# A change to a kernel

A Trainium2 kernel in raw Bass for eight cores. Each change is traced through the code before it is run; then its result is given, and at the end why.

## The inputs

From the reference program:

~~~python
kernel_name = 'mk_seq_postln_d1_jaxref_2048_ff2b0a'
def setup_inputs(seed: int = 0):
    np.random.seed(seed)
    _w = jnp.asarray
    def _L0_attn_setup():
        import jax, jax.numpy as jnp
        import numpy as np
        H = 16
        KVH = 4
        D = 128
        HID = 2048
        EPS = 1e-06
        GROUPS = H // KVH
        def elu_plus_one(x):
            return jax.nn.elu(x) + 1.0
        def _repeat_kv(x, b, s):
            x = x.reshape(b, s, KVH, 1, D)
            x = jnp.broadcast_to(x, (b, s, KVH, GROUPS, D))
            return x.reshape(b, s, H * D)
        def _split_heads(x, b, s, nh):
            return x.reshape(b, s, nh, D).transpose(0, 2, 1, 3)
        key = jax.random.key(seed)
        ks = jax.random.split(key, 8)
        s = 0.02
        return {'hidden_states': jax.random.normal(ks[0], (2, 4096, HID), jnp.float32), 'Wq': jax.random.normal(ks[1], (H * D, HID), jnp.float32) * s, 'bq': jnp.zeros((H * D,), jnp.float32), 'Wk': jax.random.normal(ks[2], (KVH * D, HID), jnp.float32) * s, 'bk': jnp.zeros((KVH * D,), jnp.float32), 'Wv': jax.random.normal(ks[3], (KVH * D, HID), jnp.float32) * s, 'bv': jnp.zeros((KVH * D,), jnp.float32), 'Wo': jax.random.normal(ks[4], (HID, H * D), jnp.float32) * s}
    _L0_attn_in = _L0_attn_setup()
    def _L0_ffn_setup():
        import jax, jax.numpy as jnp
        import numpy as np
        D_MODEL = 2048
        D_FF = 8192
        def absmean_quant(w):
            scale = jnp.mean(jnp.abs(w))
            mask = (jnp.abs(w) >= scale * 0.7).astype(w.dtype)
            return jnp.sign(w) * mask
        key = jax.random.key(seed)
        k_x, k_w1, k_w2 = jax.random.split(key, 3)
        x = jax.random.normal(k_x, (4, 4096, D_MODEL), dtype=jnp.float32)
        w1 = jax.random.normal(k_w1, (D_FF, D_MODEL), dtype=jnp.float32)
        b1 = jnp.zeros((D_FF,), dtype=jnp.float32)
        w2 = jax.random.normal(k_w2, (D_MODEL, D_FF), dtype=jnp.float32)
        b2 = jnp.zeros((D_MODEL,), dtype=jnp.float32)
        return {'x': x, 'w1': w1, 'b1': b1, 'w2': w2, 'b2': b2}
    _L0_ffn_in = _L0_ffn_setup()
    _d = {
        "L0_attn_hidden_states": _L0_attn_in["hidden_states"],
        "L0_attn_Wq": _L0_attn_in["Wq"],
        "L0_attn_bq": _L0_attn_in["bq"],
        "L0_attn_Wk": _L0_attn_in["Wk"],
        "L0_attn_bk": _L0_attn_in["bk"],
        "L0_attn_Wv": _L0_attn_in["Wv"],
        "L0_attn_bv": _L0_attn_in["bv"],
        "L0_attn_Wo": _L0_attn_in["Wo"],
        "L0_ffn_w1": _L0_ffn_in["w1"],
        "L0_ffn_b1": _L0_ffn_in["b1"],
        "L0_ffn_w2": _L0_ffn_in["w2"],
        "L0_ffn_b2": _L0_ffn_in["b2"],
    }
    _x0 = _d["L0_attn_hidden_states"]
    _d["L0_attn_hidden_states"] = jax.random.normal(jax.random.fold_in(jax.random.key(seed), 1), (4, 4096, 2048), dtype=_x0.dtype)
    del _x0
    return _d
~~~

## The kernel

This version passes the check below. Parts that the changes do not touch are left out, as marked.

~~~python
import contextlib
import numpy as np
import concourse.bass as bass
import concourse.mybir as mybir
from concourse.bass_utils import run_bass_kernel_spmd
F32 = mybir.dt.float32
BF16 = mybir.dt.bfloat16
FP8 = mybir.dt.float8e4
AF = mybir.ActivationFunctionType
ALU = mybir.AluOpType
EPS_ATTN = 1e-6
EPS_LN = 1e-5
# ... lines 13 to 16 left out
KB = 1024
NSC = 32
# ... lines 19 to 51 stand in the diff
ITEMS += [(c, g) for c in range(2, NCH) for g in range(4)]
# ... lines 53 to 64 stand in the diff
    es = contextlib.ExitStack()
    def din(name, shape):
        return nc.dram_tensor(name, shape, F32, kind="ExternalInput").ap()
# ... lines 68 to 73 left out
    w1h = din("w1h", [64, 128, 2048])
# ... lines 75 to 77 left out
    bv = din("bv", [128, 512])
    b1 = din("b1", [128, 64])
# ... lines 80 to 88 stand in the diff
    RW = nc.alloc_sbuf_tensor("RW", [128, 16384], BF16)
    MA = nc.alloc_sbuf_tensor("MA", [128, 4096], F32)
    MB = nc.alloc_sbuf_tensor("MB", [128, 4096], F32)
# ... lines 92 to 98 stand in the diff
    ident = nc.alloc_sbuf_tensor("ident", [128, 128], BF16).ap()
    kvsb = nc.alloc_sbuf_tensor("kvsb", [128, 512], BF16).ap()
# ... lines 101 to 103 left out
    b1_sb = nc.alloc_sbuf_tensor("b1_sb", [128, 64], F32).ap()
# ... lines 105 to 111 left out
    c_eps_ln = nc.alloc_sbuf_tensor("c_eps_ln", [128, 1], F32).ap()
    PBt = [nc.alloc_psum_tensor(f"PB{i}", [128, 512], F32) for i in range(8)]
    PB = [t.ap() for t in PBt]
# ... lines 115 to 119 left out
    def x_quarter(blk, q):
        base = r3 if blk < 4 else r1
# ... lines 122 to 127 left out
    def stage(j):
        return maf[:, j * 2048:(j + 1) * 2048] if j < 2 else mbf[:, 0:2048]
# ... lines 130 to 163 left out
    def wo_sb(ic, g):
        base, o = (rw, 0) if g < 2 else (r1, 0)
        o += ic * 1024 + (g % 2) * 512
        return base[:, o:o + 512]
    def wo_pair(half, pr):
        base, o = (rw, 0) if half == 0 else (r1, 0)
        return base[:, o + pr * 2048: o + (pr + 1) * 2048]
# ... lines 171 to 174 left out
    x1bf = mbb[:, 6144:8192]
    def w1q_sb(k):
        return mc8[:, (k % 4) * 2048:(k % 4 + 1) * 2048]
    def zt(i):
        return mcf[:, 2048 + (i % 2) * 512: 2048 + (i % 2 + 1) * 512]
    def w2q_sb(s, g, q):
# ... lines 181 to 200 stand in the diff
    def st_all(c):
        return stats[:, (c % 8) * 24:(c % 8 + 1) * 24]
    def sem(name):
        return es.enter_context(nc.semaphore(name))
    def sems(name, n):
        return [sem(f"{name}{i}") for i in range(n)]
    d_bq, d_b1, d_bk, d_bv, d_b2 = [sem(n) for n in ("d_bq", "d_b1", "d_bk", "d_bv", "d_b2")]
    d_wk, d_wv, d_x0 = sems("d_wk", 4), sems("d_wv", 4), sems("d_x0_", 4)
    d_x = sems("d_x", 8)
    d_st = sems("d_st", 3)
    d_h = sems("d_h", 3)
# ... lines 212 to 236 stand in the diff
    N_ST = [sum(w_slot(b) == j for b in range(NW_FULL)) for j in range(3)]
    def w_tile(i):
        return w1h[i] if i < 64 else w2h[(i - 64) // 16, (i - 64) % 16]
    def w_half(u):
        return w_tile(NW_FULL + u // 2)[:, (u % 2) * 1024:(u % 2 + 1) * 1024]
# ... lines 242 to 247 left out
    def sync_program(e):
        e.dma_start(out=bk1bc, in_=bk).then_inc(d_bk, 16)
        e.dma_start(out=bvbc, in_=bv).then_inc(d_bv, 16)
# ... lines 251 to 256 stand in the diff
            e.dma_start(out=stage(w_slot(i)), in_=w_tile(i)).then_inc(d_st[w_slot(i)], 16)
        for i in range(NW_ATT):
            load_w(i)
        e.wait_ge(t_q, 61)
        e.dma_start(out=yslot(0), in_=xres[0]).then_inc(d_yi[0], 16)
        e.dma_start(out=yslot(1), in_=xres[1]).then_inc(d_yi[1], 16)
        load_w(NW_ATT)
        load_w(NW_ATT + 1)
# ... lines 265 to 280 stand in the diff
            elif u == 2:
                e.wait_ge(t_tr, 2 * NCH)
# ... lines 283 to 301 stand in the diff
                e.wait_ge(a_abs, NW_ALL)
# ... lines 303 to 337 stand in the diff
        for q in range(4):
            e.dma_start(out=rw[:, q * 2048:(q + 1) * 2048], in_=wkh[q]).then_inc(d_wk[q], 16)
            e.dma_start(out=x_quarter(0, q), in_=xb[0, q]).then_inc(d_x0[q], 16)
        for q in range(4):
            e.dma_start(out=rw[:, 8192 + q * 2048: 8192 + (q + 1) * 2048],
                        in_=wvh[q]).then_inc(d_wv[q], 16)
        e.memset(ident, 1.0).then_inc(p_id)
        e.wait_ge(p_id, 1)
        e.affine_select(ident, ident, pattern=[[-1, 128]], compare_op=ALU.is_equal, fill=0.0,
                        base=0, channel_multiplier=1).then_inc(p_id)
# ... lines 348 to 361 left out
        for pr in range(8):
            if pr % 4 == 0:
                e.wait_ge(t_q, 55 + 3 * (pr // 4))
            e.dma_start(out=wo_pair(1, pr), in_=woh[1, pr]).then_inc(d_wo[1], 16)
        e.wait_ge(d_b2, 16)
        for c in range(NCH):
            e.wait_ge(v_xb, c + 1)
            e.tensor_tensor(yslot(c), yslot(c), b2bc, ALU.add).then_inc(p_b2)
            e.wait_ge(p_b2, c + 1)
            e.dma_start(out=x1s[c], in_=yslot(c)).then_inc(d_x1[c % 3], 16)
# ... lines 372 to 388 stand in the diff
                        in_=w2q_sb(0, g, q)).then_inc(d_w2s[g % 2], 16)
        def store_z(s, g, c):
            i = s * 32 + g * 8 + c
            e.wait_ge(v_z, i + 1)
# ... lines 393 to 428 left out
    def tensor_program(e):
        def kv_products(sc):
            e.wait_ge(v_sk, sc + 1)
            e.wait_ge(v_sv, sc + 1)
            for h in range(4):
                ins = e.matmul(PB[4 + h][:, 0:129], sk_sb(sc)[:, h * 128:(h + 1) * 128],
# ... lines 435 to 437 left out
        for sc in range(NSC):
            blk, cc = sc // 4, sc % 4
# ... lines 440 to 444 left out
            for dc in range(16):
# ... lines 446 to 448 left out
                ins = e.matmul(PB[sc % 2], xs(blk % 4, dc)[:, cc * 128:(cc + 1) * 128], wk_sb(dc),
# ... lines 450 to 455 left out
            for dc in range(16):
                if sc == 0 and dc % 4 == 0:
                    e.wait_ge(d_wv[dc // 4], 16)
                ins = e.matmul(PB[2 + sc % 2], xs(blk % 4, dc)[:, cc * 128:(cc + 1) * 128], wv_sb(dc),
# ... lines 460 to 476 left out
        for n, (ic, t) in enumerate(QORD):
# ... lines 478 to 481 left out
            for dc in range(16):
                ins = e.matmul(PB[n % 3], wq_sb(ic)[:, dc * 128:(dc + 1) * 128], x_own(t, dc),
# ... lines 484 to 487 left out
        def transposes(c):
            e.wait_ge(v_xb, c + 1)
            if c == 0:
                e.wait_ge(a_l, 64)
                e.wait_ge(p_id, 2)
            for half in range(2):
                if c >= 1:
                    e.wait_ge(a_x1T, 2 * c - 1 + half)
                for j in range(8):
                    dc = half * 8 + j
                    ins = e.transpose(PBb[5 + half][:, j * 128:(j + 1) * 128],
                                      x1bf[:, dc * 128:(dc + 1) * 128], ident)
                ins.then_inc(t_tr)
        def threshold(no, bank):
            e.wait_ge(v_thr, N_THR[no] + no + 2)
            e.matmul(PB[bank][:, 0:1], ones, thr[:, 6:7], start=True, stop=True).then_inc(t_thr)
        for i, (c, g) in enumerate(ITEMS):
# ... lines 505 to 509 left out
            else:
                e.wait_ge(v_y, i - 3)
            if i == 4:
                e.wait_ge(d_wo[1], 128)
            if g == 0 and c % 4 == 0:
                e.wait_ge(v_at, QORD.index((15, c // 4)) + 1)
            for ic in range(16):
                ins = e.matmul(PB[WO_BANK[i % 4]], attn_chunk(c, ic), wo_sb(ic, g),
                               start=(ic == 0), stop=(ic == 15))
            ins.then_inc(t_wo)
            if i < 2:
                qkv(62 + i)
# ... lines 522 to 564 stand in the diff
                    for q in range(16):
                        if P == 0:
                            if s == 0:
# ... lines 568 to 589 stand in the diff
            for q in range(16):
                if c == 0 and q % 4 == 0:
# ... lines 592 to 598 stand in the diff
    def vector_program(e):
        e.memset(c_none, -1.0).then_inc(v_init)
# ... lines 601 to 603 left out
        for sc in range(2):
            e.memset(sv_sb(sc), 1.0).then_inc(v_init)
        e.wait_ge(d_bk, 16)
        e.tensor_scalar(bk1bc, bk1bc, 1.0, None, ALU.add).then_inc(v_init)
        e.wait_ge(d_bq, 16)
        e.tensor_scalar(bq1_sb, bq_sb, 1.0, None, ALU.add).then_inc(v_init)
# ... lines 610 to 612 left out
        for sc in range(NSC):
# ... lines 614 to 646 left out
        def make_threshold(no):
            b = N_THR[no] + no
            if no == 0:
                e.wait_ge(a_abs, 64)
                res = wres[:, 0:64]
                e.tensor_scalar(res, wsum[:, 0:64], -K2048, None, ALU.add).then_inc(v_thr)
            else:
                nf = NW_FULL - 64
                res = wres
                e.wait_ge(a_abs, NW_ALL)
                e.tensor_scalar(res[:, 0:nf], wsum[:, 64:NW_FULL], -K2048, None, ALU.add).then_inc(v_thr)
                e.tensor_scalar(res[:, nf:], wsum[:, NW_FULL:], -K2048 / 2, None, ALU.add).then_inc(v_thr)
# ... lines 659 to 665 stand in the diff
            e.wait_ge(v_thr, b + 4)
            e.tensor_scalar(thr[:, 2 * no:2 * no + 1], thr[:, 2 * no + 1:2 * no + 2], -1.0, None,
                            ALU.mult).then_inc(v_thr)
            e.wait_ge(v_thr, b + 5)
        def ternary(dst, src, no, nb, signal):
            if nb >= 1:
                e.wait_ge(*last_tern[0])
            e.tensor_single_scalar(b8t, src, thr[:, 2 * no:2 * no + 1], ALU.is_le,
                                   saturate=False).then_inc(v_b)
            e.wait_ge(v_b, nb + 1)
            e.scalar_tensor_tensor(dst, src, thr[:, 2 * no + 1:2 * no + 2], b8t,
                                   ALU.is_ge, ALU.subtract, saturate=False).then_inc(signal)
# ... lines 678 to 686 stand in the diff
            r = g * 16 + q
            e.wait_ge(d_st[r % 3], w2_load_no(r))
            if g >= 1:
                if q == 0:
                    e.wait_ge(d_w2s[(g - 1) % 2], 256 * ((g - 1) // 2 + 1))
                if q < 15:
# ... lines 693 to 700 stand in the diff
            c, g = ITEMS[j]
            e.wait_ge(v_y, j + 1)
            e.bn_stats(st(c, g), yslot(c)[:, g * 512:(g + 1) * 512]).then_inc(v_bn)
            if j in ENDS:
                e.wait_ge(v_bn, j + 1)
                if c >= 2:
                    e.wait_ge(a_rs, c - 1)
                e.bn_aggr(mv[:, 2 * (c % 2):2 * (c % 2) + 2], st_all(c)).then_inc(v_ag)
        def finish_chunk(c):
            e.wait_ge(a_rs, c + 1)
            e.tensor_scalar(yslot(c), yslot(c), mv[:, 2 * (c % 2):2 * (c % 2) + 1],
                            rstd[:, c % 2:c % 2 + 1], ALU.subtract, ALU.mult).then_inc(v_x1)
# ... lines 713 to 718 left out
        for i, (c, g) in enumerate(ITEMS):
# ... lines 720 to 725 left out
            e.tensor_tensor(y, PB[WO_BANK[i % 4]], y, ALU.add).then_inc(v_y)
# ... lines 727 to 732 left out
            if i == THR1_ITEM - 1:
                make_threshold(0)
            if i in PRE_ITEM:
# ... lines 736 to 746 stand in the diff
            e.wait_ge(t_z, i + 1)
            e.wait_ge(d_zt[i % 2], 16 * (i // 2 + 1))
            e.tensor_tensor(zt(i), PB[F2_BANK[c // 4][c % 4]], zt(i), ALU.add).then_inc(v_z)
            e.wait_ge(v_z, i + 1)
# ... lines 751 to 756 stand in the diff
            tern_w2(0, q)
        for c in range(4):
            evict_z(0, 0, c)
        for g in range(4):
            if g < 3:
                for q in range(12):
                    tern_w2(g + 1, q)
            for c in range(4, 8):
                evict_z(0, g, c)
            if g < 3:
                for q in range(12, 16):
                    tern_w2(g + 1, q)
# ... lines 769 to 771 left out
        e.wait_ge(v_lt, 8)
        e.wait_ge(a_rs2, 1)
        for c in range(8):
# ... lines 775 to 781 stand in the diff
        for c in range(8):
            i = 56 + c
            e.wait_ge(t_z, i + 1)
            e.wait_ge(d_zb[c % 3], 32 * (c // 3 + 1))
            zg = zbuf(c % 3)[:, 1536:2048]
            e.tensor_tensor(zg, PB[F2_BANK[c // 4][c % 4]], zg, ALU.add).then_inc(v_z)
            e.wait_ge(v_z, i + 1)
            e.bn_stats(st(c, 3), zg).then_inc(v_bz)
            e.wait_ge(v_bz, i + 1)
            e.bn_aggr(mv[:, 2 * c:2 * c + 2], st_all(c)).then_inc(v_lt)
            e.wait_ge(v_lt, 8 + c + 1)
# ... lines 793 to 795 left out
    def scalar_program(e):
# ... lines 797 to 800 left out
        def abs_half(u):
            e.wait_ge(d_h[u % 3], 16 * (u // 3 + 1))
            i = NW_FULL + u
            e.activation(stage_half(u), stage_half(u), AF.Abs, accum_out=wsum[:, i:i + 1]).then_inc(a_abs)
        e.wait_ge(v_init, 6)
        for sc in range(NSC):
# ... lines 807 to 835 left out
        def chunk_rstd(c):
# ... lines 837 to 841 left out
            e.activation(lnv[:, c % 2:c % 2 + 1], mv[:, 2 * (c % 2) + 1:2 * (c % 2) + 2], AF.Ln,
                         bias=c_eps_ln).then_inc(a_ls)
# ... lines 844 to 860 left out
        def rstd_all():
            e.wait_ge(v_lt, 8)
            e.wait_ge(v_x1, NCH)
            e.activation(lnv, mv.rearrange("p (c two) -> p c two", two=2)[:, :, 1], AF.Ln,
                         bias=c_eps_ln).then_inc(a_ls2)
            e.wait_ge(a_ls2, 1)
            e.activation(rstd, lnv, AF.Exp, scale=-0.5).then_inc(a_rs2)
        def load_x1r(s, g, c):
            i = s * 32 + g * 8 + c
            if i == 0:
                for j in range(3):
                    e.wait_ge(d_x1[j], 16 * (6 if j == 0 else 5))
                e.wait_ge(v_thr, N_THR[2])
            if i >= 2:
# ... lines 875 to 907 stand in the diff
                            in_=x1s[8 + c, :, 1536:2048]).then_inc(d_zb[c % 3], 16)
        for c in range(8):
            e.wait_ge(v_lt, 8 + c + 1)
            e.wait_ge(v_ln, 8)
            e.activation(lnv[:, c:c + 1], mv[:, 2 * c + 1:2 * c + 2], AF.Ln, bias=c_eps_ln).then_inc(a_ls2)
            e.wait_ge(a_ls2, 2 + c)
            e.activation(rstd[:, c:c + 1], lnv[:, c:c + 1], AF.Exp, scale=-0.5).then_inc(a_rs2)
# ... lines 915 to 929 left out
def kernel(L0_attn_hidden_states, L0_attn_Wq, L0_attn_bq, L0_attn_Wk,
# ... lines 931 to 951 left out
    for c in range(8):
        b, half = c // 2, c % 2
# ... lines 954 to 966 left out
    for c in range(8):
        b, half = c // 2, c % 2
        outp[b, half * 2048:(half + 1) * 2048, :] = res.results[c]["out"]
    return outp
~~~

## The check

Each version is built for the chip and then run in the instruction-level simulator with its race detector on. The run must end, and the outputs must be finite and agree with the reference within bounds. A version can fail by a data race, a semaphore race, a deadlock, NaN or inf, wrong values, a read of memory that it has not written, or a refusal by the build. The simulator fills memory that was never written with NaN and refuses most reads of bytes that still belong to an earlier tile. The race detector takes semaphore waits and drains, with what follows from them, as order. Queue order serves between TensorE's matmuls and transposes, except in the row-tile case below; on another engine it does not order a compute instruction's write after an earlier compute instruction's read, whatever the distance. It also counts as data races, when nothing orders them, two engines on one PSUM bank and 32-partition quadrant, reads included; two matmuls from different row tiles of one tiling mode into one bank and quadrant; and two Pool instructions in which different Q7 cores both read or both write the same 16 partitions, the cores being counted from each operand's start partition. A wait on an engine's compute instruction covers its earlier compute instructions. Most reads of SBUF or PSUM bytes last written under another tensor's name are refused, padding included.

## Change 1, to the kernel above

~~~diff
--- before.py
+++ after.py
@@ -19,33 +19,30 @@
 NCH = 16
 NFC = 64
 W_KV0 = 6
-NW_KV = 32
-NW_Q = 40
-NW_WO = 24
+NW_KV = 22
+NW_Q = 32
+NW_WO = 14
 NW_ATT = NW_KV + NW_Q
 NW_FULL = NW_ATT + NW_WO
-NW_ALL = NW_FULL + 2 * (128 - NW_FULL)
-NW_HALF = NW_ALL - NW_FULL
+NW_HALF = 2 * (128 - NW_FULL)
+NW_ALL = NW_FULL + NW_HALF
 NW_COL2 = NW_ALL - 64
+NU = 64
+NU_CL = 4
+THR2_QUAD = 58
 def w_behind_kv(sc):
-    if sc < W_KV0:
-        return range(0)
-    a = sc - W_KV0 + max(0, sc - 26)
-    return range(a, a + (2 if sc >= 26 else 1))
+    a = sc - W_KV0
+    return range(a, a + 1) if 0 <= a < NW_KV else range(0)
 def w_behind_q(n):
-    a = NW_KV + n // 2 + (n + 1) // 8
-    return range(a, NW_KV + (n + 1) // 2 + (n + 2) // 8)
+    return range(NW_KV + n // 2, NW_KV + (n + 1) // 2)
 def w_behind_wo(i):
-    if i < 40:
-        return range(NW_ATT + (i + 1) // 2, NW_ATT + (i + 2) // 2)
-    a = NW_ATT + 20 + (i - 44) // 6
-    return range(a, a + 1) if i in (44, 50, 56, 62) else range(0)
-def w_behind_f(k):
-    return range(min(NW_HALF, 3 * k // 2), min(NW_HALF, 3 * (k + 1) // 2))
+    a = NW_ATT + i // 3
+    return range(a, a + 1) if i % 3 == 0 and i < 3 * NW_WO else range(0)
+def w_behind_u(u):
+    n = THR2_QUAD - 2
+    return range(NW_HALF * min(u, n) // n, NW_HALF * min(u + 1, n) // n)
 def w_slot(i):
-    if i < NW_ATT:
-        return i % 2
-    return (i - NW_ATT) % 3 if i < NW_ATT + 20 else 2
+    return i % 2 if i < NW_ATT else (i - NW_ATT) % 3
 QORD = [(ic, t) for ic in range(13) for t in range(4)]
 QORD += [(ic, t) for t in range(4) for ic in range(13, 16)]
 ITEMS = [(0, 0), (0, 1), (1, 0), (1, 1), (0, 2), (0, 3), (1, 2), (1, 3)]
@@ -53,12 +50,11 @@
 LAST = {c: ITEMS.index((c, 3)) for c in range(NCH)}
 ENDS = {i: c for c, i in LAST.items()}
 WO_BANK = [7, 1, 2, 0]
-F1_BANK = [(3, 4), (1, 2), (7, 0), (5, 6)]
-F2_BANK = [[3, 4, 1, 2], [7, 0, 5, 6]]
-THR1_ITEM = 10
+CL_BANK = [[3, 1, 2, 0], [4, 7, 5, 6], [0, 1, 2, 3], [4, 5, 6, 7]]
+F2_BANK = [[4, 5, 6, 7], [0, 1, 2, 3]]
+THR1_ITEM = 34
 W1_PRE = 4
 PRE_ITEM = [48, 52, 56, 60]
-THR2_STEP = 45
 W2_PRE = 3
 def build_nc():
     nc = bass.Bass("TRN2", target_bir_lowering=False)
@@ -80,9 +76,8 @@
     b2 = din("b2", [128, 2048])
     out = nc.dram_tensor("out", [2048, 2048], F32, kind="ExternalOutput").ap()
     x1s = nc.dram_tensor("x1s", [16, 128, 2048], F32, kind="Internal").ap()
-    x1td = nc.dram_tensor("x1td", [2, 128, 8192], BF16, kind="Internal").ap()
+    hd = nc.dram_tensor("hd", [2, 2, 128, 64 * 512], BF16, kind="Internal").ap()
     zs = nc.dram_tensor("zs", [16, 128, 2048], F32, kind="Internal").ap()
-    w1qd = nc.dram_tensor("w1qd", [64, 128, 2048], FP8, kind="Internal").ap()
     w2qd = nc.dram_tensor("w2qd", [4, 128, 64 * 512], FP8, kind="Internal").ap()
     R1 = nc.alloc_sbuf_tensor("R1", [128, 32768], BF16)
     R3 = nc.alloc_sbuf_tensor("R3", [128, 32768], BF16)
@@ -92,7 +87,7 @@
     MC = nc.alloc_sbuf_tensor("MC", [128, 3072], F32)
     r1, r1f = R1.ap(), R1.bitcast(F32).ap()
     r3, r3f, r38 = R3.ap(), R3.bitcast(F32).ap(), R3.bitcast(FP8).ap()
-    rw = RW.ap()
+    rw, rwf, rw8 = RW.ap(), RW.bitcast(F32).ap(), RW.bitcast(FP8).ap()
     maf, mab = MA.ap(), MA.bitcast(BF16).ap()
     mbf, mbb, mb8 = MB.ap(), MB.bitcast(BF16).ap(), MB.bitcast(FP8).ap()
     mcf, mcb, mc8 = MC.ap(), MC.bitcast(BF16).ap(), MC.bitcast(FP8).ap()
@@ -181,20 +176,39 @@
         if s == 0 and g == 0 and q < W2_PRE:
             return mb8[:, (10 + 2 * q) * KB:(12 + 2 * q) * KB]
         return r38[:, q * 2048:(q + 1) * 2048]
-    def hid(fc):
-        if fc < 16:
-            return rw[:, fc * 1024:(fc + 1) * 1024]
-        if fc < 48:
-            return r1[:, (fc - 16) * 1024:(fc - 15) * 1024]
-        return r3[:, 16384 + (fc - 48) * 1024: 16384 + (fc - 47) * 1024]
-    def x1T(s, t, dc):
-        if s == 0:
-            base, o = r3, t * 8192
-        else:
-            base, o = (mab if t == 0 else mbb), 0
-        return base[:, o + dc * 512: o + (dc + 1) * 512]
-    def zre(c):
-        return r3f[:, (c % 3) * 2048:(c % 3 + 1) * 2048]
+    def w_half_block(fc, hf):
+        return w1q_sb(fc)[:, hf * 1024:(hf + 1) * 1024]
+    def w_sum(j, i):
+        o = (j % 2) * 5120 + i * 1024
+        return rw8[:, o:o + 1024]
+    def xblk(P, hf, th):
+        o = (2 * P + th) * 8192 + hf * 4096
+        return r3[:, o:o + 4096]
+    def xsum(P, i):
+        o = (P * 3 + i) * 4096
+        return r1[:, o:o + 4096]
+    def tq(u, i):
+        o = 2560 + ((u % 2) * 4 + i) * 512
+        return rwf[:, o:o + 512]
+    def hb(P, half, par):
+        base, o = (rw, 13312) if P == 0 else (r1, 30720)
+        o += half * 1024 + par * 512
+        return base[:, o:o + 512]
+    def hb_half(P, half):
+        base, o = (rw, 13312) if P == 0 else (r1, 30720)
+        return base[:, o + half * 1024: o + (half + 1) * 1024]
+    def hid(fc, half):
+        if half == 0:
+            o = (24576 + fc * 512) if fc < 12 else (fc - 12) * 512 if fc < 60 else 30720 + (fc - 60) * 512
+            return r1[:, o:o + 512]
+        if fc < 32:
+            return rw[:, fc * 512:(fc + 1) * 512]
+        return r3[:, 16384 + (fc - 32) * 512: 16384 + (fc - 31) * 512]
+    def hid_rows(a, b, half):
+        base, o = (r1, (24576 + a * 512) if a < 12 else (a - 12) * 512 if a < 60 else 30720) if half == 0 else (
+            (rw, a * 512) if a < 32 else (r3, 16384 + (a - 32) * 512))
+        return base[:, o:o + (b - a) * 512]
+    zre = stage
     zbuf = stage
     def st(c, g):
         return stats[:, (c % 8) * 24 + g * 6:(c % 8) * 24 + (g + 1) * 6]
@@ -212,25 +226,46 @@
     d_wq = sems("d_wq", 3)
     d_wo = sems("d_wo", 2)
     d_yi, d_y, d_x1 = sems("d_yi", 3), sems("d_y", 3), sems("d_x1_", 3)
-    d_w1s, d_w2s = sems("d_w1s", 4), sems("d_w2s", 2)
-    d_sp = sem("d_sp")
-    d_x1t = sems("d_x1t", 2)
+    d_w2s = sems("d_w2s", 2)
+    d_hs = sems("d_hs", 4)
+    d_ha, d_hb = sems("d_ha", 4), sems("d_hb", 4)
     d_zt, d_zs = sems("d_zt", 2), sems("d_zs", 2)
     d_zl, d_o1, d_zb, d_o2 = sems("d_zl", 3), sems("d_o1_", 3), sems("d_zb", 3), sems("d_o2_", 3)
-    d_w1l = sems("d_w1l", 4)
     d_w2l = sems("d_w2l", 4)
-    t_k, t_v, t_kv, t_q, t_n, t_qk, t_wo, t_tr, t_thr, t_h, t_w2, t_z = [
+    t_k, t_v, t_kv, t_q, t_n, t_qk, t_wo, t_tr, t_thr, t_cl, t_m, t_w2, t_z = [
         sem(n) for n in ("t_k", "t_v", "t_kv", "t_q", "t_n", "t_qk", "t_wo", "t_tr", "t_thr",
-                         "t_h", "t_w2", "t_z")]
+                         "t_cl", "t_m", "t_w2", "t_z")]
     (v_init, v_kb, v_sk, v_sv, v_kvev, v_m, v_sq, v_at, v_y, v_bn, v_ag, v_x1, v_xb, v_thr,
-     v_b, v_w1, v_w2, v_z, v_bz, v_ln, v_lt) = [
+     v_b, v_w1, v_w2, v_z, v_bz, v_ln, v_lt, v_bs, v_q) = [
         sem(n) for n in ("v_init", "v_kb", "v_sk", "v_sv", "v_kvev", "v_m", "v_sq", "v_at", "v_y",
                          "v_bn", "v_ag", "v_x1", "v_xb", "v_thr", "v_b", "v_w1", "v_w2", "v_z",
-                         "v_bz", "v_ln", "v_lt")]
-    a_e, a_abs, a_eq, a_l, a_r, a_x1T, a_ls, a_rs, a_h, a_ls2, a_rs2 = [
+                         "v_bz", "v_ln", "v_lt", "v_bs", "v_q")]
+    a_e, a_abs, a_eq, a_l, a_r, a_x1T, a_ls, a_rs, a_h, a_c, a_ls2, a_rs2 = [
         sem(n) for n in ("a_e", "a_abs", "a_eq", "a_l", "a_r", "a_x1T", "a_ls", "a_rs", "a_h",
-                         "a_ls2", "a_rs2")]
-    p_id, p_b2 = sem("p_id"), sem("p_b2")
+                         "a_c", "a_ls2", "a_rs2")]
+    p_id, p_b2, p_bs, p_q, p_c = [sem(n) for n in ("p_id", "p_b2", "p_bs", "p_q", "p_c")]
+    M1, M4, M5, M6, M7, M2, M3 = range(1, 8)
+    def n_m(u, i):
+        return 7 * (u - NU_CL) + i
+    C1, C4, C5 = 1, 2, 3
+    def n_c(u, i):
+        return 3 * (u - NU_CL) + i
+    VD, VG, VH, VF, VC21, VC12 = range(1, 7)
+    def n_q(u, i):
+        return 6 * (u - NU_CL) + i
+    HF, H21, H12, H22 = range(1, 5)
+    def n_h(u, i):
+        return 4 * u + i
+    def n_hs(j):
+        return 16 * (j + 1)
+    Q5, Q1, Q6, Q7, Q2 = range(1, 6)
+    def n_qs(j, i):
+        return 5 * (j - NU_CL // 2) + i
+    def n_pc(u):
+        return 2 * (u - NU_CL) + 2
+    def m_bank(u, i):
+        return (n_m(u, i) - 1) % 8
+    THR2_BANK = m_bank(THR2_QUAD, M7)
     N_THR = [0, 5, 11]
     N_W = [16 * (1 + sum(w_slot(b) == w_slot(i) for b in range(i))) for i in range(NW_FULL)]
     W_PREV = [max([b for b in range(i) if w_slot(b) == w_slot(i)], default=-1) for i in range(NW_FULL)]
@@ -251,6 +286,10 @@
         e.dma_start(out=bq_sb, in_=bq).then_inc(d_bq, 16)
         e.dma_start(out=b1_sb, in_=b1).then_inc(d_b1, 16)
         e.wait_ge(t_k, W_KV0 - 1)
+        def load_hid(P, half, a, b, signal):
+            e.wait_ge(d_hs[2 * P + half], n_hs((b - 1) // 2))
+            e.dma_start(out=hid_rows(a, b, half),
+                        in_=hd[P, half, :, a * 512:b * 512]).then_inc(signal, 16)
         def load_w(i):
             if W_PREV[i] >= 0:
                 e.wait_ge(a_abs, W_PREV[i] + 1)
@@ -265,16 +304,14 @@
         e.wait_ge(t_q, 64)
         e.dma_start(out=yslot(2), in_=xres[2]).then_inc(d_yi[2], 16)
         e.dma_start(out=b2bc, in_=b2).then_inc(d_b2, 16)
-        for i in range(NW_ATT + 2, NW_ATT + 21):
+        for i in range(NW_ATT + 2, NW_FULL):
             load_w(i)
-        for k in range(W1_PRE):
-            if k < 2:
-                e.wait_ge(a_abs, NW_ATT + 19 + k)
+        def load_w1(k):
+            if k >= 2:
+                e.wait_ge(v_w1, k - 1)
             else:
-                e.wait_ge(v_w1, k - 1)
+                e.wait_ge(a_abs, NW_FULL - 2 + k if NW_WO % 3 == 2 else NW_FULL)
             e.dma_start(out=stage(k % 2), in_=w1h[k]).then_inc(d_st[k % 2], 16)
-            if k >= 1:
-                load_w(NW_ATT + 20 + k)
         def load_half(u):
             if u < 2:
                 e.wait_ge(a_abs, NW_FULL)
@@ -283,19 +320,20 @@
             else:
                 e.wait_ge(a_abs, NW_FULL + u - 2)
             e.dma_start(out=stage_half(u), in_=w_half(u)).then_inc(d_h[u % 3], 16)
-        for k in range(W1_PRE, NFC):
-            e.wait_ge(v_w1, k - 1)
-            e.dma_start(out=stage(k % 2), in_=w1h[k]).then_inc(d_st[k % 2], 16)
-            if k == W1_PRE:
-                load_half(0)
-                load_half(1)
-            if k == W1_PRE + 1:
-                load_half(2)
-            if k >= 6:
-                for u in w_behind_f(k - 6):
-                    if u + 3 < NW_HALF:
-                        load_half(u + 3)
-        for r in range(64):
+        for k in range(5):
+            load_w1(k)
+        for h in range(3):
+            load_half(h)
+        for u in range(NU):
+            if 5 + u < NFC and u >= 1:
+                load_w1(4 + u)
+            for h in w_behind_u(u - 1) if u >= 1 else ():
+                if h + 3 < NW_HALF:
+                    load_half(h + 3)
+            if u == 32:
+                load_hid(0, 0, 0, 12, d_ha[0])
+        load_w1(NFC - 1)
+        def load_w2(r):
             if r < 2:
                 e.wait_ge(v_w1, 63 + r)
             elif r == 2:
@@ -303,35 +341,47 @@
             else:
                 e.wait_ge(v_w2, r - 2)
             e.dma_start(out=stage(r % 3), in_=w2h[r // 16, r % 16]).then_inc(d_st[r % 3], 16)
-        for j in range(4):
-            e.wait_ge(d_w1s[j], 16 * 16)
-        e.wait_ge(t_h, 128)
-        for k in range(4):
-            e.dma_start(out=w1q_sb(k), in_=w1qd[k]).then_inc(d_w1l[k % 4], 16)
-        e.wait_ge(v_w2, 64)
-        e.wait_ge(d_sp, 32)
-        e.dma_start(out=mab, in_=x1td[0]).then_inc(d_x1t[0], 16)
-        e.wait_ge(t_z, 4)
-        e.dma_start(out=mbb, in_=x1td[1]).then_inc(d_x1t[1], 16)
-        for k in range(4, NFC):
-            e.wait_ge(t_h, 128 + 2 * (k - 3))
-            e.dma_start(out=w1q_sb(k), in_=w1qd[k]).then_inc(d_w1l[k % 4], 16)
-            if k == 40:
-                e.wait_ge(d_w2s[0], 16 * 32)
-                e.wait_ge(d_w2s[1], 16 * 32)
-                for j in range(3):
-                    e.wait_ge(d_o1[j], 16 * (3 if j < 2 else 2))
-                for u in range(4):
-                    e.dma_start(out=r38[:, u * 8192:(u + 1) * 8192],
-                                in_=w2qd[0, :, u * 8192:(u + 1) * 8192]).then_inc(d_w2l[u], 16)
+        for r in range(3):
+            load_w2(r)
+        e.wait_ge(t_m, n_m(62, M3))
+        load_hid(0, 0, 12, 36, d_ha[1])
+        load_w2(3)
+        e.wait_ge(t_m, n_m(63, M3))
+        load_hid(0, 0, 36, 60, d_ha[2])
+        load_w2(4)
+        e.wait_ge(d_hs[2], n_hs(31))
+        e.wait_ge(d_hs[3], n_hs(31))
+        load_hid(0, 0, 60, 64, d_ha[3])
+        e.wait_ge(v_q, n_q(63, VC12))
+        e.wait_ge(p_c, n_pc(63))
+        e.wait_ge(a_h, n_h(63, H22))
+        e.wait_ge(d_hs[1], n_hs(31))
+        for i in range(4):
+            load_w2(5 + i)
+            load_hid(0, 1, 16 * i, 16 * i + 16, d_hb[i])
+        for r in range(9, 64):
+            load_w2(r)
+        e.wait_ge(t_z, 28)
+        load_hid(1, 0, 0, 12, d_ha[0])
+        load_hid(1, 0, 12, 36, d_ha[1])
+        load_hid(1, 0, 36, 60, d_ha[2])
+        load_hid(1, 0, 60, 64, d_ha[3])
+        def reload_w2(g, qt):
+            if qt < 3:
+                e.wait_ge(t_w2, 15 * (3 + g) + 4 * (qt + 1))
+            else:
+                e.wait_ge(t_z, 8 * (4 + g))
+            e.dma_start(out=r38[:, qt * 8192:(qt + 1) * 8192],
+                        in_=w2qd[g, :, qt * 8192:(qt + 1) * 8192]).then_inc(d_w2l[qt], 16)
+        e.wait_ge(d_w2s[0], 16 * 32)
+        e.wait_ge(d_w2s[1], 16 * 32)
+        for qt in range(4):
+            reload_w2(0, qt)
+        for i in range(4):
+            load_hid(1, 1, 16 * i, 16 * i + 16, d_hb[i])
         for g in range(1, 4):
-            for u in range(4):
-                if u < 3:
-                    e.wait_ge(t_w2, 45 + 15 * (g - 1) + 4 * (u + 1))
-                else:
-                    e.wait_ge(t_z, 32 + 8 * g)
-                e.dma_start(out=r38[:, u * 8192:(u + 1) * 8192],
-                            in_=w2qd[g, :, u * 8192:(u + 1) * 8192]).then_inc(d_w2l[u], 16)
+            for qt in range(4):
+                reload_w2(g, qt)
         for j in range(3):
             e.wait_ge(d_o2[j], 16 * (3 if j < 2 else 2))
     def gpsimd_program(e):
@@ -372,17 +422,41 @@
             if c + 3 < NCH:
                 e.wait_ge(d_x1[c % 3], 16 * (c // 3 + 1))
                 e.dma_start(out=yslot(c + 3), in_=xres[c + 3]).then_inc(d_y[c % 3], 16)
-            if c == 13:
-                for k in range(W1_PRE):
-                    e.wait_ge(v_w1, k + 1)
-                    e.dma_start(out=w1qd[k], in_=w1q_sb(k)).then_inc(d_w1s[k % 4], 16)
-                e.wait_ge(a_x1T, 24)
-                e.dma_start(out=x1td[0], in_=r3[:, 16384:24576]).then_inc(d_sp, 16)
+            if c == 14:
+                e.wait_ge(t_wo, 64)
+                e.tensor_tensor(xsum(0, 1), xblk(0, 0, 0), xblk(0, 0, 1), ALU.add).then_inc(p_bs)
         e.wait_ge(a_x1T, 32)
-        e.dma_start(out=x1td[1], in_=r3[:, 24576:32768]).then_inc(d_sp, 16)
-        for k in range(W1_PRE, NFC):
-            e.wait_ge(v_w1, k + 1)
-            e.dma_start(out=w1qd[k], in_=w1q_sb(k)).then_inc(d_w1s[k % 4], 16)
+        e.wait_ge(d_x1[0], 16 * 6)
+        e.tensor_tensor(xsum(1, 1), xblk(1, 0, 0), xblk(1, 0, 1), ALU.add).then_inc(p_bs)
+        def sum_block(j, i):
+            a11, a12 = w_half_block(2 * j, 0), w_half_block(2 * j, 1)
+            a21, a22 = w_half_block(2 * j + 1, 0), w_half_block(2 * j + 1, 1)
+            if i == Q5:
+                e.wait_ge(v_w1, 2 * j + 1)
+                if j >= 4:
+                    e.wait_ge(t_m, n_m(2 * (j - 2) + 1, M3))
+                e.tensor_tensor(w_sum(j, 0), a11, a12, ALU.add, saturate=False).then_inc(p_q)
+            else:
+                if i == Q1:
+                    e.wait_ge(v_w1, 2 * j + 2)
+                x, y, op, k = {Q1: (a11, a22, ALU.add, 1), Q6: (a21, a11, ALU.subtract, 2),
+                               Q7: (a12, a22, ALU.subtract, 3), Q2: (a21, a22, ALU.add, 4)}[i]
+                e.tensor_tensor(w_sum(j, k), x, y, op, saturate=False).then_inc(p_q)
+        def last_sums(u):
+            e.wait_ge(v_q, n_q(u, VC12))
+            e.tensor_tensor(tq(u, 3), tq(u, 3), tq(u, 2), ALU.add).then_inc(p_c)
+            e.wait_ge(p_c, n_pc(u) - 1)
+            e.tensor_tensor(tq(u, 3), tq(u, 3), tq(u, 1), ALU.subtract).then_inc(p_c)
+        for i in (Q5, Q1, Q6, Q7, Q2):
+            sum_block(2, i)
+        for u in range(NU_CL, NU):
+            j, P = u // 2, u % 2
+            if u > NU_CL:
+                last_sums(u - 1)
+            if j + 1 < 32:
+                for i in (Q5,) if P == 0 else (Q1, Q6, Q7, Q2):
+                    sum_block(j + 1, i)
+        last_sums(NU - 1)
         def store_w2(g, q):
             e.wait_ge(v_w2, g * 16 + q + 1)
             e.dma_start(out=w2qd[g, :, q * 2048:(q + 1) * 2048],
@@ -522,43 +596,82 @@
             if i - 4 in ENDS:
                 transposes(ENDS[i - 4])
             if i == THR1_ITEM:
-                e.wait_ge(v_at, 64)
                 threshold(0, 4)
+        for u in range(NU_CL):
+            j, P = u // 2, u % 2
+            e.wait_ge(v_w1, 2 * j + 2)
+            for o, (th, par) in enumerate(((0, 0), (0, 1), (1, 0), (1, 1))):
+                if u == 0:
+                    e.wait_ge(v_y, (60, 62, 63, 64)[o])
+                    e.wait_ge(a_x1T, 16)
+                if u == 1:
+                    if o == 0:
+                        e.wait_ge(v_thr, N_THR[1])
+                        e.wait_ge(a_x1T, 24)
+                    if o == 2:
+                        e.wait_ge(a_x1T, 32)
+                if u >= 2:
+                    e.wait_ge(a_h, 4 * (u - 2) + 4)
+                for dc in range(16):
+                    ins = e.matmul(PB[CL_BANK[u][o]], w1q_sb(2 * j + par)[:, dc * 128:(dc + 1) * 128],
+                                   xblk(P, dc // 8, th)[:, (dc % 8) * 512:(dc % 8 + 1) * 512],
+                                   start=(dc == 0), stop=(dc == 15))
+                ins.then_inc(t_cl)
+                if u == 0 and o == 2:
+                    transposes(15)
+        def product(u, i, w, x):
+            for dc in range(8):
+                ins = e.matmul(PB[m_bank(u, i)], w[:, dc * 128:(dc + 1) * 128], x[:, dc * 512:(dc + 1) * 512],
+                               start=(dc == 0), stop=(dc == 7))
+            ins.then_inc(t_m)
+        for u in range(NU_CL, NU):
+            j, P = u // 2, u % 2
+            first = u == NU_CL
+            if u == THR2_QUAD:
+                e.wait_ge(v_q, n_q(u - 1, VH))
+                threshold(1, THR2_BANK)
+            if P == 0:
+                e.wait_ge(p_q, n_qs(j, Q1))
+            if u < NU_CL + 2:
+                e.wait_ge(v_bs, 2 * P + 2)
+            if first:
+                e.wait_ge(a_h, 12)
+            elif u >= NU_CL + 2:
+                e.wait_ge(v_q, n_q(u - 2, VC12))
+            product(u, M1, w_sum(j, 1), xsum(P, 0))
+            if u < NU_CL + 2:
+                e.wait_ge(v_bs, 4 + 2 * P + 2)
+            if not first:
+                e.wait_ge(a_c, n_c(u - 1, C1))
+            product(u, M4, w_half_block(2 * j + 1, 1), xblk(P, 1, 0))
+            if not first:
+                e.wait_ge(a_c, n_c(u - 1, C4))
+            product(u, M5, w_sum(j, 0), xblk(P, 1, 1))
+            if P == 0:
+                e.wait_ge(p_q, n_qs(j, Q6))
+            if u < NU_CL + 2:
+                e.wait_ge(p_bs, P + 1)
+            if not first:
+                e.wait_ge(a_c, n_c(u - 1, C5))
+            product(u, M6, w_sum(j, 2), xsum(P, 1))
+            if P == 0:
+                e.wait_ge(p_q, n_qs(j, Q7))
+            if u == THR2_QUAD:
+                e.wait_ge(v_thr, N_THR[2])
+            if first:
+                e.wait_ge(a_h, 16)
+            else:
+                e.wait_ge(v_q, n_q(u - 1, VH))
+            product(u, M7, w_sum(j, 3), xsum(P, 2))
+            if P == 0:
+                e.wait_ge(p_q, n_qs(j, Q2))
+            if not first:
+                e.wait_ge(v_q, n_q(u - 1, VF))
+            product(u, M2, w_sum(j, 4), xblk(P, 0, 0))
+            if not first:
+                e.wait_ge(v_q, n_q(u - 1, VC21))
+            product(u, M3, w_half_block(2 * j, 0), xblk(P, 0, 1))
         for s in range(2):
-            for k in range(NFC):
-                if s == 0:
-                    if k == 1:
-                        e.wait_ge(v_y, 64)
-                    if k >= 4:
-                        e.wait_ge(a_h, 2 * (k - 4) + 2)
-                    if k == 0:
-                        e.wait_ge(v_thr, N_THR[1])
-                        e.wait_ge(a_x1T, 16)
-                    if k == 2:
-                        transposes(15)
-                    if k == 3:
-                        e.wait_ge(a_x1T, 32)
-                    if k == THR2_STEP:
-                        e.wait_ge(a_h, 2 * (THR2_STEP - 2) + 2)
-                        threshold(1, F1_BANK[(THR2_STEP - 2) % 4][0])
-                    if k == THR2_STEP + 2:
-                        e.wait_ge(v_thr, N_THR[2])
-                    e.wait_ge(v_w1, k + 1)
-                else:
-                    if k == 0:
-                        e.wait_ge(v_z, 28)
-                        e.wait_ge(d_x1t[0], 16)
-                        e.wait_ge(d_x1t[1], 16)
-                    if k == 2:
-                        e.wait_ge(v_z, 32)
-                    if k >= 4:
-                        e.wait_ge(a_h, 128 + 2 * (k - 4) + 2)
-                    e.wait_ge(d_w1l[k % 4], 16 * (k // 4 + 1))
-                for t in range(2):
-                    for dc in range(16):
-                        ins = e.matmul(PB[F1_BANK[k % 4][t]], w1q_sb(k)[:, dc * 128:(dc + 1) * 128],
-                                       x1T(s, t, dc), start=(dc == 0), stop=(dc == 15))
-                    ins.then_inc(t_h)
             for g in range(4 if s == 0 else 3):
                 for P in range(2):
                     p = s * 8 + 2 * g + P
@@ -568,22 +681,27 @@
                                 e.wait_ge(v_w2, g * 16 + q + 1)
                             elif q % 4 == 0:
                                 e.wait_ge(d_w2l[q // 4], 16 * (g + 1))
-                        if g == 0 and q == 0:
-                            e.wait_ge(a_h, s * 128 + (124 if P == 0 else 128))
-                        if g == 0 and P == 0 and q == 15:
-                            e.wait_ge(a_h, s * 128 + 128)
+                        if g == 0 and P == 0 and q in (0, 3, 9, 15):
+                            e.wait_ge(d_ha[(0, 3, 9, 15).index(q)], 16 * (s + 1))
+                        if g == 0 and P == 1 and q % 4 == 0:
+                            e.wait_ge(d_hb[q // 4], 16 * (s + 1))
                         for j in range(4):
                             fc = 4 * q + j
                             for cc in range(4):
-                                if q == 0 and j == 0 and g >= 1:
-                                    e.wait_ge(v_z, 4 * (p - 2) + cc + 1)
-                                c = P * 4 + cc
-                                ins = e.matmul(PB[F2_BANK[P][cc]], hid(fc)[:, c * 128:(c + 1) * 128],
+                                if fc == 0:
+                                    if p >= 2:
+                                        e.wait_ge(v_z, 4 * (p - 2) + cc + 1)
+                                    elif p == 0:
+                                        e.wait_ge(v_q, n_q(62, VC12))
+                                        e.wait_ge(a_c, n_c(63, C5))
+                                    elif cc == 0:
+                                        e.wait_ge(v_q, n_q(63, VC12))
+                                ins = e.matmul(PB[F2_BANK[P][cc]], hid(fc, P)[:, cc * 128:(cc + 1) * 128],
                                                w2q_sb(s, g, q)[:, j * 512:(j + 1) * 512],
                                                start=(fc == 0), stop=(fc == 63))
                                 if fc == 63:
                                     ins.then_inc(t_z)
-                        if P == 1 and q < 15 and g < 3:
+                        if P == 1 and q < 15:
                             ins.then_inc(t_w2)
         for c in range(8):
             e.wait_ge(v_z, 48 + c + 1)
@@ -592,7 +710,8 @@
                     e.wait_ge(d_w2l[q // 4], 16 * 4)
                 for j in range(4):
                     fc = 4 * q + j
-                    ins = e.matmul(PB[F2_BANK[c // 4][c % 4]], hid(fc)[:, c * 128:(c + 1) * 128],
+                    ins = e.matmul(PB[F2_BANK[c // 4][c % 4]],
+                                   hid(fc, c // 4)[:, (c % 4) * 128:(c % 4 + 1) * 128],
                                    w2q_sb(1, 3, q)[:, j * 512:(j + 1) * 512],
                                    start=(fc == 0), stop=(fc == 63))
             ins.then_inc(t_z)
@@ -659,7 +778,7 @@
             e.wait_ge(v_thr, b + 1)
             e.reduce_sum(thr[:, 6:7], res, mybir.AxisListType.X).then_inc(v_thr)
             e.wait_ge(t_thr, no + 1)
-            bank = 4 if no == 0 else F1_BANK[(THR2_STEP - 2) % 4][0]
+            bank = 4 if no == 0 else THR2_BANK
             e.tensor_scalar(thr[:, 4:5], PB[bank][:, 0:1], C24, CBAR, ALU.mult, ALU.add).then_inc(v_thr)
             e.wait_ge(v_thr, b + 3)
             e.tensor_scalar(thr[:, 2 * no + 1:2 * no + 2], thr[:, 4:5], C07, None, ALU.mult).then_inc(v_thr)
@@ -678,9 +797,10 @@
         last_tern = [None]
         def tern_w1(k):
             e.wait_ge(d_st[k % 2], w1_load_no(k))
-            if k >= 4:
-                e.wait_ge(t_h, 2 * (k - 4) + 2)
-                e.wait_ge(d_w1s[k % 4], 16 * (k // 4))
+            if 4 <= k < 8:
+                e.wait_ge(t_cl, 8 * (k // 2 - 1))
+            elif k >= 8:
+                e.wait_ge(t_m, n_m(2 * (k // 2 - 2) + 1, M3))
             ternary(w1q_sb(k), stage(k % 2), 0, k, v_w1)
             last_tern[0] = (v_w1, k + 1)
         def tern_w2(g, q):
@@ -693,8 +813,10 @@
                     e.wait_ge(t_w2, 15 * (g - 1) + q + 1)
                 else:
                     e.wait_ge(t_z, 8 * g)
+            elif q == 0:
+                e.wait_ge(a_abs, NW_ALL)
             elif q == W2_PRE:
-                e.wait_ge(t_h, 128)
+                e.wait_ge(t_m, n_m(62, M3))
             ternary(w2q_sb(0, g, q), stage(r % 3), 1, 64 + r, v_w2)
             last_tern[0] = (v_w2, r + 1)
         def bn_item(j):
@@ -736,11 +858,50 @@
                 tern_w1(PRE_ITEM.index(i))
         bn_item(63)
         finish_chunk(15)
-        for k in range(W1_PRE, NFC):
-            tern_w1(k)
-            if k - W1_PRE == THR2_STEP - 1:
+        e.wait_ge(a_x1T, 16)
+        e.tensor_tensor(xsum(0, 0), xblk(0, 0, 0), xblk(0, 1, 1), ALU.add).then_inc(v_bs)
+        e.tensor_tensor(xsum(0, 2), xblk(0, 1, 0), xblk(0, 1, 1), ALU.add).then_inc(v_bs)
+        e.wait_ge(a_x1T, 32)
+        e.tensor_tensor(xsum(1, 0), xblk(1, 0, 0), xblk(1, 1, 1), ALU.add).then_inc(v_bs)
+        e.wait_ge(d_x1[1], 16 * 5)
+        e.tensor_tensor(xsum(1, 2), xblk(1, 1, 0), xblk(1, 1, 1), ALU.add).then_inc(v_bs)
+        tern_w1(4)
+        tern_w1(5)
+        e.wait_ge(v_bs, 4)
+        for P in range(2):
+            e.wait_ge(t_cl, 12 + 4 * P)
+            e.wait_ge(p_bs, P + 1)
+            e.tensor_tensor(xblk(P, 0, 1), xblk(P, 0, 1), xblk(P, 1, 1), ALU.subtract).then_inc(v_bs)
+            e.tensor_tensor(xblk(P, 1, 0), xblk(P, 1, 0), xblk(P, 0, 0), ALU.subtract).then_inc(v_bs)
+        def sum_c12(u):
+            e.wait_ge(t_m, n_m(u, M3))
+            e.tensor_tensor(tq(u, 2), PB[m_bank(u, M3)], tq(u, 2), ALU.add).then_inc(v_q)
+        for u in range(NU_CL, NU):
+            j, P = u // 2, u % 2
+            if u > NU_CL:
+                sum_c12(u - 1)
+            if u == THR2_QUAD:
                 make_threshold(1)
-        for q in range(W2_PRE):
+            if j + 1 < 32:
+                tern_w1(2 * (j + 1) + P)
+            elif u == NU - 1:
+                tern_w2(0, 0)
+            e.wait_ge(a_c, n_c(u, C5))
+            if u >= NU_CL + 2:
+                e.wait_ge(a_h, n_h(u - 2, H22))
+            e.tensor_tensor(tq(u, 3), tq(u, 1), tq(u, 2), ALU.subtract).then_inc(v_q)
+            e.wait_ge(v_q, n_q(u, VD))
+            e.tensor_tensor(tq(u, 0), tq(u, 0), tq(u, 3), ALU.add).then_inc(v_q)
+            e.wait_ge(t_m, n_m(u, M6))
+            e.wait_ge(v_q, n_q(u, VG))
+            e.tensor_tensor(tq(u, 3), PB[m_bank(u, M6)], tq(u, 0), ALU.add).then_inc(v_q)
+            e.wait_ge(t_m, n_m(u, M7))
+            e.wait_ge(v_q, n_q(u, VH))
+            e.tensor_tensor(tq(u, 0), PB[m_bank(u, M7)], tq(u, 0), ALU.add).then_inc(v_q)
+            e.wait_ge(t_m, n_m(u, M2))
+            e.tensor_tensor(tq(u, 1), PB[m_bank(u, M2)], tq(u, 1), ALU.add).then_inc(v_q)
+        sum_c12(NU - 1)
+        for q in range(1, W2_PRE):
             tern_w2(0, q)
         def evict_z(s, g, c):
             i = s * 32 + g * 8 + c
@@ -751,6 +912,7 @@
             e.bn_stats(st(c, g), zt(i)).then_inc(v_bz)
         def aggregate(s):
             e.wait_ge(v_bz, 32 * (s + 1))
+            e.wait_ge(a_rs, NCH)
             for c in range(8):
                 e.bn_aggr(mv[:, 2 * c:2 * c + 2], st_all(c)).then_inc(v_lt)
         for q in range(W2_PRE, 16):
@@ -775,7 +937,6 @@
             e.wait_ge(d_zl[c % 3], 16 * (c // 3 + 1))
             e.tensor_scalar(zre(c), zre(c), mv[:, 2 * c:2 * c + 1], rstd[:, c:c + 1],
                             ALU.subtract, ALU.mult).then_inc(v_ln)
-        e.wait_ge(v_ln, 8)
         for g in range(3):
             for c in range(8):
                 evict_z(1, g, c)
@@ -875,33 +1036,79 @@
                 e.wait_ge(d_zs[i % 2], n_zst(i - 2))
                 e.wait_ge(v_bz, i - 1)
             e.dma_start(out=zt(i), in_=x1s[s * 8 + c, :, g * 512:(g + 1) * 512]).then_inc(d_zt[i % 2], 16)
+        def store_hid(u, half):
+            j, P = u // 2, u % 2
+            e.wait_ge(a_h, n_h(u, H21 if half == 0 else H22))
+            e.dma_start(out=hd[P, half, :, 2 * j * 512:(2 * j + 2) * 512],
+                        in_=hb_half(P, half)).then_inc(d_hs[2 * P + half], 16)
+        def gelu(u, half, par, src):
+            j, P = u // 2, u % 2
+            if j == 0 and P == 1:
+                e.wait_ge(p_b2, NCH)
+            if j >= 1 and par == 0:
+                e.wait_ge(d_hs[2 * P + half], n_hs(j - 1))
+            e.activation(hb(P, half, par), src, AF.Gelu,
+                         bias=b1_sb[:, 2 * j + par:2 * j + par + 1]).then_inc(a_h)
         e.wait_ge(d_b1, 16)
-        for s in range(2):
-            for k in range(NFC):
-                for t in range(2):
-                    e.wait_ge(t_h, s * 128 + 2 * k + t + 1)
-                    if s == 0 and k == 16 and t == 0:
-                        for j in range(3):
-                            e.wait_ge(d_x1[j], 16 * (6 if j == 0 else 5))
-                    if s == 0 and k == 48 and t == 0:
-                        e.wait_ge(d_sp, 32)
-                    e.activation(hid(k)[:, t * 512:(t + 1) * 512], PB[F1_BANK[k % 4][t]], AF.Gelu,
-                                 bias=b1_sb[:, k:k + 1]).then_inc(a_h)
-                if s == 0 and k == 2:
+        for u in range(NU_CL):
+            for o, (th, par) in enumerate(((0, 0), (0, 1), (1, 0), (1, 1))):
+                e.wait_ge(t_cl, 4 * u + o + 1)
+                gelu(u, th, par, PB[CL_BANK[u][o]])
+                if o % 2 == 1:
+                    store_hid(u, th)
+                if u == 0 and o == 2:
                     evict_x1T(15)
-                if s == 0:
-                    for u in w_behind_f(k):
-                        abs_half(u)
-                if s == 1 and k == 3:
-                    rstd_all()
-            for g in range(4 if s == 0 else 3):
-                for c in range(8):
-                    load_x1r(s, g, c)
+            for h in w_behind_u(u):
+                abs_half(h)
+        def copy_product(u, i, k, slot):
+            e.wait_ge(t_m, n_m(u, i))
+            if u >= NU_CL + 2 and k != C1:
+                e.wait_ge(p_c, n_pc(u - 2))
+            if u >= NU_CL + 2:
+                e.wait_ge(a_h, n_h(u - 2, H22))
+            e.activation(tq(u, slot), PB[m_bank(u, i)], AF.Copy).then_inc(a_c)
+        for u in range(NU_CL, NU):
+            halves = list(w_behind_u(u))
+            if u > NU_CL:
+                e.wait_ge(v_q, n_q(u - 1, VC12))
+                gelu(u - 1, 1, 0, tq(u - 1, 2))
+            copy_product(u, M1, C1, 0)
+            if u > NU_CL:
+                store_hid(u - 1, 0)
+            for h in halves[:1]:
+                abs_half(h)
+            copy_product(u, M4, C4, 1)
+            copy_product(u, M5, C5, 2)
+            if u > NU_CL:
+                e.wait_ge(p_c, n_pc(u - 1))
+                gelu(u - 1, 1, 1, tq(u - 1, 3))
+            for h in halves[1:]:
+                abs_half(h)
+            if u > NU_CL:
+                store_hid(u - 1, 1)
+            e.wait_ge(v_q, n_q(u, VF))
+            gelu(u, 0, 0, tq(u, 0))
+            e.wait_ge(v_q, n_q(u, VC21))
+            gelu(u, 0, 1, tq(u, 1))
+        store_hid(NU - 1, 0)
+        e.wait_ge(v_q, n_q(NU - 1, VC12))
+        gelu(NU - 1, 1, 0, tq(NU - 1, 2))
+        e.wait_ge(p_c, n_pc(NU - 1))
+        gelu(NU - 1, 1, 1, tq(NU - 1, 3))
+        store_hid(NU - 1, 1)
+        for g in range(4):
+            for c in range(8):
+                load_x1r(0, g, c)
+        rstd_all()
+        for g in range(3):
+            for c in range(8):
+                load_x1r(1, g, c)
         for c in range(8):
             if c == 0:
-                e.wait_ge(t_h, 256)
                 e.wait_ge(d_zs[0], 16 * 28)
                 e.wait_ge(d_zs[1], 16 * 28)
+                for j in range(3):
+                    e.wait_ge(d_o1[j], 16 * (3 if j < 2 else 2))
             if c < 3:
                 e.dma_start(out=zbuf(c % 3)[:, 0:1536], in_=zs[8 + c, :, 0:1536]).then_inc(d_zb[c % 3], 16)
                 e.dma_start(out=zbuf(c % 3)[:, 1536:2048],
~~~

### Trace

1. The diff in order.
 - Constants: `NW_KV` 22, `NW_Q` 32, `NW_WO` 14. So `NW_ATT` = 54, `NW_FULL` = 68, `NW_HALF` = 120, `NW_ALL` = 188. `w_behind_*` and `w_slot` are rewritten.
 - Banks: `CL_BANK`, new `F2_BANK`, `m_bank`; `THR1_ITEM` becomes 34.
 - DRAM: `hd` replaces `x1td` and `w1qd`.
 - SBUF views: `w_sum`, `tq`, `hb` in RW; `xsum`, `hb` in R1; `hid` is split by half; `zre = stage`.
 - Semaphores: `d_hs`, `d_ha`, `d_hb`, `t_cl`, `t_m`, `v_q`, `v_bs`, `a_c`, `p_*`.
 - Sync: new load order through `load_w1`, `load_half`, `load_hid`, `load_w2`, `reload_w2`.
 - Pool: sums of x and of weights, and `last_sums`.
 - Tensor: four classical quads, then seven products per quad; the `v_at` wait before threshold 0 goes.
 - Vector: ternary waits, x sums, output sums.
 - Scalar: product copies, gelu, hidden stores.

2. Is the algebra right? With A from `w_half_block` and B from `xblk`, the products are M1=(A11+A22)(B11+B22), M4=A22(B21−B11), M5=(A11+A12)B22, M6=(A21−A11)(B11+B12), M7=(A12−A22)(B21+B22), M2=(A21+A22)B11 and M3=A11(B12−B22). `tq(u,0)` ends as M1+M4−M5+M7, `tq(u,1)` as M2+M4, `tq(u,2)` as M3+M5. `tq(u,3)` ends as (M1+M4−M5+M6)+(M3+M5)−(M2+M4) = M1+M3+M6−M2. These are C11, C21, C12 and C22, and each gelu takes the matching one. The weight sums lie in −2..2, small integers. The algebra holds.

3. Do the regions fit? `w_sum` takes RW bytes 0..10239, `tq` 10240..26623, `hb` for P=0 26624..30719. In R1 elements, `xsum` takes 0..24575 and `hb` for P=1 takes 30720..32767. `hid` half 0 takes 24576..30719, 0..24575, then 30720..32767. None of the live ranges among these overlap.

4. Are PSUM banks reused safely? Bank = (n−1)%8, so each product follows the one eight earlier. M4(u) follows M1(u−1), closed by `n_c(u - 1, C1)`; M5 by C4, M6 by C5, M7 follows M6 by VH, M2 follows M7 by VF, M3 follows M2 by VC21. M1(u) follows M3(u−2) by `n_q(u - 2, VC12)`. At u=4, banks 0..3 wait `a_h` 12 and bank 4 waits 16. Threshold 1 uses M7(58)'s bank after VH(57). All are ordered.

5. Is `tq` reused safely? Copies at u≥6 wait `a_h` for H22(u−2); slots 1 and 2 also wait `p_c`. VD waits H22(u−2) before writing slot 3. Pool's in-place pair waits `n_pc(u) - 1`. This closes.

6. Staging of full weight tiles. `w_slot(i)` is `i % 2 if i < NW_ATT else (i - NW_ATT) % 3`. Tile 65 has slot 11%3=2, tile 66 has 12%3=0, tile 67 has 13%3=1. `load_w` waits `a_abs, W_PREV[i] + 1`, so tile b is finished only when `a_abs` is b+1. Tile 66 waits 64 (tile 63) and tile 67 waits 65 (tile 64). Both are consistent.

7. What guards the first W1 loads into those slots? `e.wait_ge(a_abs, NW_FULL - 2 + k if NW_WO % 3 == 2 else NW_FULL)`. 14%3 is 2, so k=0 waits 66 and k=1 waits 67. Stage 0 was last given to tile 66, whose Abs brings `a_abs` to 67. Stage 1 was last given to tile 67, which brings it to 68. Both waits are one short. As a comparison, the old code waited `NW_ATT + 19 + k`, where slot 0's last tile was NW_ATT+18, exactly b+1.

8. Does another line close it? Scalar order: `w_behind_wo` puts tile 65 at item 33, tile 66 at item 36, tile 67 at item 39. `a_abs` is 66 after item 33. Sync has already issued tiles 66 and 67 and then issues `dma_start(out=stage(0), in_=w1h[0])`. Between them stand only `load_w(67)` with wait 65 and this wait of 66. No wait on `d_st[0]` exists in sync, and tile 66's DMA completion is awaited only by its Abs, still ahead at item 36. The two transfers into stage 0 are therefore unordered. The Trainium skill's DMA page says DMAs on one queue are not ordered against each other and only the completion semaphore orders them. The Abs of tile 66, which reads and writes stage 0 in place, is also unordered with the W1 transfer. The same happens for k=1 with tile 67 in stage 1, since reaching 67 says only that tile 66 is done.

9. Is the semaphore hit as well? Tile 66 and W1 tile 0 both increment `d_st[0]`, so scalar's wait for tile 66 can be met by a mix of both. That is a companion fault. The second transfer's bytes are touched before its completion increments, so the memory conflict comes first. The threshold sum would also take a wrong tile.

10. `load_hid(0, 0, 0, 12, d_ha[0])` at u=32 writes R1 24576..30719. The removed k==16 block waited on all three `d_x1`. Chunk 14's store from `yslot(2)` reaches `d_x1[2]` = 80, and the printed new lines wait for that only in `load_x1r`, later. The placement of `yslot` is in a left-out line, though the `d_x1[0]` and `d_x1[1]` waits before `xsum(1,1)` and `xsum(1,2)` suggest a second overlap. It comes later in the run anyway.

11. The other reloads. `load_hid` 12..36 waits `n_m(62, M3)`, after P=0's sums; 36..60 waits quad 63; 60..64 waits `n_hs(31)` on `d_hs[2]` and `d_hs[3]`. `reload_w2` counts 15·(3+g)+4(qt+1), which fits 15 increments for each of four g at s=0. `load_hid(1,0,...)` waits `t_z` 28, the end of the last P=0 pass. These close, and no cycle of waits appears.

12. Weighing: the one-short wait on `a_abs` is certain from printed constants and lies on every schedule, around items 33 to 39, before any product code runs. The possible `yslot(2)` overlap is later and depends on an unseen line. The forecast is a data race on stage 0 between the W1 tile 0 load and tile 66's load or Abs, with a semaphore race on `d_st[0]` as the nearest alternative.

Verdict before the run: it fails with a data race (chance of passing: 4 in 100).

### Result

The version failed with a data race.

~~~text
RaceCondition: Single-core race (core 0)
WRITE(MA) without proper synchronization with prior op WRITE(MA) that updates d_st0 to 512, but this WRITE only waited on d_st0 >= 496. Both are SDMA packets (numbered per (queue, engine) ring, over the whole run, in the order their producers registered them): prior is packets on HWDGE queue of SP (qSPDynamicHW) engines 0,1,2,3,4,5,6,7,8,9,10,11,12,13,14,15 (#74 on engine 0); current is packets on HWDGE queue of SP (qSPDynamicHW) engines 0,1,2,3,4,5,6,7,8,9,10,11,12,13,14,15 (#76 on engine 0): same ring (engine 0), but no packet from #74 up to (not including) #76 carries DMB or WB, and a bit o [cut]
Prior Instruction I-187 :  SP DMACopy out=[dt.float32@MA_set:[[4096, 128], [1, 2048]]] in=[dt.float32@w2h_set+524288:[[2048, 128], [1, 2048]]] queue=qSPDynamicHW mode=Copy oob_is_err=True cce_op=AluOpType.bypass single_packet=False ant_dge_precooked=True  update:S[d_st0]+=16
Current Instruction I-191 :  SP DMACopy out=[dt.float32@MA_set:[[4096, 128], [1, 2048]]] in=[dt.float32@w1h_set:[[2048, 128], [1, 2048]]] queue=qSPDynamicHW mode=Copy oob_is_err=True cce_op=AluOpType.bypass single_packet=False ant_dge_precooked=True  update:S[d_st0]+=16
~~~

## Why change 1 failed

Another version passed the same check. Against the failing version:

~~~diff
--- before.py
+++ after.py
@@ -208,7 +208,8 @@
         base, o = (r1, (24576 + a * 512) if a < 12 else (a - 12) * 512 if a < 60 else 30720) if half == 0 else (
             (rw, a * 512) if a < 32 else (r3, 16384 + (a - 32) * 512))
         return base[:, o:o + (b - a) * 512]
-    zre = stage
+    def zre(c):
+        return stage(c % 3)
     zbuf = stage
     def st(c, g):
         return stats[:, (c % 8) * 24 + g * 6:(c % 8) * 24 + (g + 1) * 6]
@@ -310,7 +311,7 @@
             if k >= 2:
                 e.wait_ge(v_w1, k - 1)
             else:
-                e.wait_ge(a_abs, NW_FULL - 2 + k if NW_WO % 3 == 2 else NW_FULL)
+                e.wait_ge(a_abs, NW_FULL - 1 + k)
             e.dma_start(out=stage(k % 2), in_=w1h[k]).then_inc(d_st[k % 2], 16)
         def load_half(u):
             if u < 2:
~~~

The first W1 loads wait for one Abs too few. With `NW_WO = 14`, `NW_ATT` is 54 and `NW_FULL` is 68. `w_slot` puts tile 66 in `stage(0)` and tile 67 in `stage(1)`. Tile b is finished only when `a_abs` reaches b + 1, so W1 tile 0 needs 67 and W1 tile 1 needs 68. Since 14 % 3 is 2, `e.wait_ge(a_abs, NW_FULL - 2 + k if NW_WO % 3 == 2 else NW_FULL)` asks for 66 and 67.

The message names the pair. I-187 loads w2h + 524288, which is 2 · 128 · 2048, hence tile 66. It is the 32nd load of slot 0 (27 even tiles, then 54, 57, 60, 63, 66) and raises `d_st0` to 512. A count of 66 covers only the Abs of tile 63, the 31st, hence 496. I-191 then writes W1 tile 0 over the same MA bytes.

The new `e.wait_ge(a_abs, NW_FULL - 1 + k)` asks for 67 and 68 and is a cure. The rule is the DMA page's: for two DMAs that write the same bytes, the queue is no substitute for a completion semaphore. A chip is exposed too: W1 data may land before tile 66 or before its in-place Abs, spoiling the threshold sum or the weights (not run).

The trace in hindsight. The forecast was right. Steps 7 and 8 decided it, and the message confirms the pair of loads into stage 0. The item numbers 33, 36 and 39 in step 8 lean on the left-out scalar loop. The doubt of step 10 about `yslot(2)` rests on left-out lines; the passing version has the same `load_hid` lines and passed the simulator. The trace missed a later fault: `zre = stage` drops the `c % 3` of the old `zre`, so `zre(3)` to `zre(7)` all name the MB slot while the waits use `d_zl[c % 3]`. The passing version restores it; what that fault alone would give was not run.

To carry over. When a change resizes a rotation of staging slots, recompute the last user of each slot and check that the first load of the next phase waits for that user's tile number plus one, since queue order does not order two loads into one slot.
